# A change to a kernel

A Trainium2 kernel in raw Bass. Each change is traced through the code before it is run; then its result is given, and at the end why.

## The inputs

From the reference program:

~~~python
kernel_name = 'mk_vit_tower_d1_tok_img256_r4_5ad12a'
~~~

The reference program's inputs, by name, type and shape:

~~~text
x: float32 [2, 64, 64, 64]
L0_tok_bases: float32 [64, 3]
L0_tok_W_spline: float32 [64, 192]
L0_tok_b_spline: float32 [64]
L0_tok_W_base: float32 [64, 64]
L0_tok_b_base: float32 [64]
L0_attn_g: float32 []
L0_attn_W_uv: float32 [64, 384]
L0_attn_b_uv: float32 [384]
L0_attn_gamma: float32 [2, 128]
L0_attn_beta: float32 [2, 128]
L0_attn_W_o: float32 [128, 64]
L0_attn_b_o: float32 [64]
L0_ffn_ln1_w: float32 [64]
L0_ffn_ln2_w: float32 [64]
L0_ffn_wq: float32 [64, 64]
L0_ffn_wk: float32 [32, 64]
L0_ffn_wv: float32 [32, 64]
L0_ffn_wo: float32 [64, 64]
L0_ffn_router_w: float32 [8, 64]
L0_ffn_w1: float32 [8, 170, 64]
L0_ffn_w2: float32 [8, 64, 170]
L0_ffn_w3: float32 [8, 170, 64]
~~~

## The kernel

This version passes the check below. Parts that the changes do not touch are left out, as marked.

~~~python
from contextlib import ExitStack
import numpy as np
import concourse.bass as bass
from concourse import mybir
F32 = mybir.dt.float32
F32R = mybir.dt.float32r
BF16 = mybir.dt.bfloat16
ALU = mybir.AluOpType
ACT = mybir.ActivationFunctionType
AX = mybir.AxisListType
P = 128
BATCH, SEQ, C = 2, 4096, 64
TILES = BATCH * SEQ // P
BT = SEQ // P
CH = 512
CT = CH // P
CHUNKS = SEQ // CH
# ... lines 18 to 24 left out
NE, TOPK, EHID = 8, 2, 170
HIDDEN = NE * EHID
HM = -(-HIDDEN // P)
LN_EPS, RMS_EPS, NORM_EPS = 1e-5, 1e-6, 1e-5
def bcast(ap, axis, n):
    a = ap.unsqueeze(axis)
    shape = list(a.shape)
    shape[axis] = n
    return a.broadcast_to(shape)
class Chain:
    def __init__(self, eng, sem):
        self.eng, self.sem, self.n, self.base = eng, sem, 0, None
    def then(self, ins):
        ins.then_inc(self.sem, 1)
        self.n += 1
    def ready(self):
        self.eng.wait_ge(self.sem, self.n if self.base is None else self.base + self.n)
# ... lines 42 to 55 left out
        first = self.of(per) + start
        return slice(first, first + size) if self.i is None else bass.ds(first, size)
class Scope:
    def __init__(self, nc, ctx, tag):
        self.nc, self.ctx, self.tag = nc, ctx, tag
    def sb(self, name, shape, dt=F32):
        return self.ctx.enter_context(self.nc.sbuf_tensor(f"{self.tag}.{name}", shape, dt))
    def ps(self, name, shape, dt=F32):
        return self.ctx.enter_context(self.nc.psum_tensor(f"{self.tag}.{name}", shape, dt))
    def sem(self, name):
        return self.ctx.enter_context(self.nc.semaphore(f"{self.tag}.{name}"))
# ... lines 67 to 69 left out
        self.arrived = m.sem("arrived")
# ... lines 71 to 73 left out
        self.count = 16 * len(transfers)
# ... lines 75 to 95 left out
    d["routed"] = nc.dram_tensor("routed", (NE, BATCH * SEQ), F32, kind="Internal").ap()
    weights = Weights(Scope(nc, ctx, "cw"),
                   {"wraw": [P, QKV],
                    "woraw": [P, C], "ln1": [P, 1],
                    "cos": [P, BT, HD],
                    "sin": [P, BT, HD],
                    "inv_std": [P, TILES],
# ... lines 103 to 108 left out
    weights.routed = d["routed"]
    return weights
def token_embedding(nc, d, H, XC, scale, ident, next_weights):
    W = 1024
# ... lines 113 to 120 left out
        warm = m.sb("warm", [P, 1])
# ... lines 122 to 128 left out
        spread = m.sb("spread", [P, TILES])
# ... lines 130 to 151 left out
        dve_chain = m.sem("dve_chain")
# ... lines 153 to 173 left out
            def take_rows(n):
                for half in range(2):
                    act.wait_ge(hT_ready, 2 * n + half + 1)
                    if n >= 2:
                        act.wait_ge(h_ready, n - 1)
                    act.activation(hT[:, n % 2, half, :], pC[:, half, :], ACT.Copy).then_inc(hT_made, 1)
# ... lines 180 to 204 left out
            def turn(n):
                pe.wait_ge(hT_made, 2 * n + 2)
                if n >= 2:
                    pe.wait_ge(h_made, n - 1)
                for t in range(WT):
                    half, col = divmod(t * P, HALF)
                    last = pe.transpose(pH[:, n % 2, t * C:(t + 1) * C], hT[:, n % 2, half, col:col + P], ident[0:C, 0:C])
                last.then_inc(h_ready, 1)
# ... lines 213 to 274 left out
PAIRS = BT // 2
# ... lines 276 to 282 left out
    last = BATCH * CHUNKS
    jobs = [[] for _ in range(ALL_PAIRS + 1)]
# ... lines 285 to 301 left out
        first = c * PAIRS
# ... lines 303 to 320 left out
def gated_attention(nc, H, XC, scale, ident, weights):
    PLAN = gated_plan()
    SLOTS = 3
    BLOCKS_ALL = BATCH * CHUNKS
    TURNS = [job for _, _, jobs in PLAN for job in jobs if job[0] in ("rows", "base", "query", "gate", "value")]
    TURN = {job: i for i, job in enumerate(TURNS)}
    TAKEN = [sum((other[0] == "rows") == (job[0] == "rows") for other in TURNS[:i + 1]) for i, job in enumerate(TURNS)]
# ... lines 328 to 335 left out
        warm = m.sb("warm", [P, 1])
# ... lines 337 to 342 left out
        pair = m.sb("pair", [P, 2, CT, 2 * C])
# ... lines 344 to 360 left out
        apart, spread = xf[:, 0, :], xf[:, 1, :]
        pS = m.ps("pS", [P, 4, 512])
        pO = m.ps("pO", [P, 512])
        pY = m.ps("pY", [P, 512])
# ... lines 365 to 370 left out
        pair_made = m.sem("pair_made")
        turn_ready = m.sem("turn_ready")
        taken_by_act = m.sem("taken_by_act")
        taken_by_dve = m.sem("taken_by_dve")
# ... lines 375 to 389 left out
        y_ready = m.sem("y_ready")
# ... lines 391 to 394 left out
        dve_chain = m.sem("dve_chain")
        pool_chain = m.sem("pool_chain")
        block = ctx.enter_context(nc.Block())
        def wait_taken(eng, i):
            eng.wait_ge(taken_by_dve if TURNS[i][0] == "rows" else taken_by_act, TAKEN[i])
        def wait_ready(eng, job):
            eng.wait_ge(turn_ready, TURN[job] + 1)
# ... lines 402 to 408 left out
            def turn_free(job):
                if TURN[job] >= 2:
                    wait_taken(pe, TURN[job] - 2)
# ... lines 412 to 627 left out
            def take_rows(n):
                wait_ready(dve, ("rows", n))
                if n >= CHUNKS:
                    for kind in ("value", "query", "gate"):
                        wait_ready(dve, (kind, n - CHUNKS))
                dve.tensor_copy(xT[:, n % CHUNKS, :], bank(("rows", n))).then_inc(taken_by_dve, 1)
# ... lines 634 to 726 left out
        dve_chain = m.sem("dve_chain")
# ... lines 728 to 757 left out
TG = BT // 16
# ... lines 759 to 782 left out
    last = len(BLOCKS)
    size = [len(units_of(n)) for n in range(last)]
    jobs = [[[] for _ in range(size[n])] for n in range(last)]
# ... lines 786 to 823 left out
    for u, kind in ((4, "margin"), (5, "exponentials"), (6, "probabilities"), (8, "compare"), (9, "compare"), (10, "count"),
                    (11, "count"), (12, "count"), (14, "choose"), (15, "choose"), (17, "weights")):
# ... lines 826 to 828 left out
    last = len(BLOCKS)
    raw = [(n, u) for n in range(last) for u in range(len(units_of(n)))]
    jobs = causal_jobs()
# ... lines 832 to 846 left out
TURNED = ("rows", "out", "y", "wo", "project", "keys", "query", "shift", "route", "weights")
def turned_by_dve(job):
    return job[0] in ("out", "y", "wo") or job[0] == "rows" and not 0 < job[1] < FIRST and job[1] < 2 * CHUNKS
def turned_in_output(job):
    return job[0] == "project" and job[1] < FIRST
def causal_attention(nc, X2, inv_rms, ident, identb, masks, weights):
    PLAN = causal_plan()
    TURNS = [job for _, _, jobs in PLAN for job in jobs if job[0] in TURNED]
    TURN = {job: i for i, job in enumerate(TURNS)}
    TAKEN = [sum(turned_by_dve(other) == turned_by_dve(job) for other in TURNS[:i + 1]) for i, job in enumerate(TURNS)]
    SCALED_AT = {p: i + 1 for i, p in enumerate(args[0] for _, _, jobs in PLAN for kind, *args in jobs
                                                if kind == "scaled" or kind == "split" and FIRST <= args[0] < 2 * CHUNKS)}
    LASTN = len(BLOCKS) - 1
    ALL = before_block(LASTN + 1)
    with ExitStack() as ctx:
# ... lines 862 to 868 left out
        warm = m.sb("warm", [P, 2])
        hx = m.sb("hx", [P, CT, C])
        pair = m.sb("pair", [P, 2, CT, 2 * C])
# ... lines 872 to 874 left out
        turned = m.sb("turned", [P, CT, NH + NKV, HD])
# ... lines 876 to 901 left out
        rboth = m.sb("rboth", [P, 2 * NE], F32R)
        both = m.sb("both", [P, BT, 2, NE])
        logits = m.sb("logits", [P, BT, NE])
        prob = m.sb("prob", [P, BT, NE])
# ... lines 906 to 910 left out
        wT = m.sb("wT", [P, TG, P])
# ... lines 912 to 920 left out
        pair_made = m.sem("pair_made")
        turn_ready = m.sem("turn_ready")
        taken_by_act = m.sem("taken_by_act")
        taken_by_dve = m.sem("taken_by_dve")
# ... lines 925 to 942 left out
        dve_chain = m.sem("dve_chain")
# ... lines 944 to 948 left out
        router_made = m.sem("router_made")
        margin_made = m.sem("margin_made")
        exp_made = m.sem("exp_made")
# ... lines 952 to 960 left out
        def wait_taken(eng, i):
            eng.wait_ge(taken_by_dve if turned_by_dve(TURNS[i]) else taken_by_act, TAKEN[i])
        def wait_ready(eng, job):
            eng.wait_ge(turn_ready, TURN[job] + 1)
# ... lines 965 to 1010 left out
            def turn_free(job):
                same = [i for i, other in enumerate(TURNS[:TURN[job]]) if turned_in_output(other) == turned_in_output(job)]
                if same:
                    wait_taken(pe, same[-1])
            def turn_rows(p):
                turn_free(("rows", p))
                pe.wait_ge(pair_made, p + 1)
                for t in range(CT):
                    last = pe.transpose(pX[:, t * P:(t + 1) * P], pair[:, p % 2, t, :], ident[:])
                last.then_inc(turn_ready, 1)
# ... lines 1021 to 1054 left out
            def route(c):
                turn_free(("route", c))
                wait_taken(pe, TURN["rows", 2 * CHUNKS + c])
                pe.wait_ge(router_made, 1)
                for t in range(CT):
                    last = pe.matmul(pX[:, t * 2 * NE:(t + 1) * 2 * NE], xT[:, c % 2, t * P:(t + 1) * P], rboth[:],
                                     start=True, stop=True)
                last.then_inc(turn_ready, 1)
            def turn_weights():
                turn_free(("weights", 0))
                pe.wait_ge(weights_turnable, 1)
                for g in range(TG):
                    last = pe.transpose(pX[:, g * P:(g + 1) * P], turned_weights[:, g].rearrange("p e t -> p (e t)"), ident[:])
                last.then_inc(turn_ready, 1)
# ... lines 1069 to 1074 left out
            def turn_y(n):
                turn_free(("y", n))
                pe.wait_ge(y_made, n + 1)
                for t in range(CT):
                    last = pe.transpose(pX[:, t * P:(t + 1) * P], ypair[:, t, :], ident[:])
                last.then_inc(turn_ready, 1)
# ... lines 1081 to 1200 left out
            def store_weights():
                wait_taken(sp, TURN["weights", 0])
                for e in range(NE):
                    sp.dma_start(weights.routed[e, 0:SEQ].rearrange("(g t p) -> t g p", t=16, p=P),
                                 wT[e * 16:(e + 1) * 16, :, :]).then_inc(routed_stored, 16)
# ... lines 1206 to 1234 left out
            def take_rows(p):
                wait_ready(act, ("rows", p))
                if p >= 2 * CHUNKS + 2:
                    wait_ready(act, ("route", p - 2 * CHUNKS - 2))
                elif p >= 2:
                    wait_ready(act, ("project", p - 2))
                act.activation(xT[:, p % 2, :], pX[:], ACT.Copy).then_inc(taken_by_act, 1)
            def take_route(c):
                wait_ready(act, ("route", c))
                act.activation(both[:, c * CT:(c + 1) * CT, :, :].rearrange("p t w e -> p (t w e)"), pX[:, 0:CT * 2 * NE],
                               ACT.Copy).then_inc(taken_by_act, 1)
            def take_weights():
                wait_ready(act, ("weights", 0))
                act.activation(wT[:].rearrange("p g t -> p (g t)"), pX[:, 0:TG * P], ACT.Copy).then_inc(taken_by_act, 1)
# ... lines 1249 to 1251 left out
            def exponentials():
                act.wait_ge(margin_made, 1)
                act.activation(prob[:], logits[:], ACT.Exp).then_inc(exp_made, 1)
# ... lines 1255 to 1313 left out
        def _(pool):
            chain = Chain(pool, pool_chain)
            def split(p):
                b, c, tiles = chunk_of(p)
# ... lines 1318 to 1338 left out
            def scaled(p):
                b, c, tiles = chunk_of(p)
# ... lines 1341 to 1362 left out
        def _(dve):
# ... lines 1364 to 1377 left out
            def take_rows(p):
                wait_ready(dve, ("rows", p))
                dve.tensor_copy(xT[:, p % 2, :], pX[:]).then_inc(taken_by_dve, 1)
# ... lines 1381 to 1426 left out
            def mean_squares():
                dve.wait_ge(sums_made, CHUNKS)
                dve.tensor_scalar(mean_square[:], inv_rms[:, 0:BT], 1.0 / C, RMS_EPS, ALU.mult, ALU.add).then_inc(mean_made, 1)
# ... lines 1430 to 1432 left out
            def router():
                rraw = weights["rraw"]
                chain.then(dve.tensor_scalar(rraw[:], rraw[:], weights["ln2"][:, 0:1], None, ALU.mult))
                chain.ready()
                chain.then(dve.tensor_copy(rboth[:, 0:NE], rraw[:]))
                chain.ready()
                dve.tensor_tensor(rboth[:, NE:2 * NE], rraw[:], rboth[:, 0:NE].bitcast(F32),
                                  ALU.subtract).then_inc(router_made, 1)
            def margin():
                wait_taken(dve, TURN["route", CHUNKS - 1])
                chain.then(dve.tensor_tensor(logits[:], both[:, :, 0, :], both[:, :, 1, :], ALU.add))
                chain.ready()
                chain.then(dve.tensor_reduce(top[:], logits[:], AX.X, ALU.max))
                chain.ready()
                dve.tensor_tensor(logits[:], logits[:], bcast(top[:], 2, NE), ALU.subtract).then_inc(margin_made, 1)
            def probabilities():
                dve.wait_ge(exp_made, 1)
                chain.then(dve.tensor_reduce(top[:], prob[:], AX.X, ALU.add))
                chain.ready()
                chain.then(dve.reciprocal(top[:], top[:]))
                chain.ready()
                chain.then(dve.tensor_tensor(prob[:], prob[:], bcast(top[:], 2, NE), ALU.mult))
                chain.ready()
            def compare(part):
# ... lines 1457 to 1465 left out
            def count_gaps(part):
                for gap in (2 + 2 * part, 3 + 2 * part):
                    chain.ready()
                    for count, part_of in ((ahead, slice(gap, NE)), (behind, slice(0, NE - gap))):
                        chain.then(dve.tensor_tensor(count[:, :, part_of], count[:, :, part_of],
                                                     no_less[:, gap - 1, :, 0:NE - gap], ALU.add))
            def choose(part):
# ... lines 1473 to 1481 left out
                else:
# ... lines 1483 to 1486 left out
                    dve.tensor_tensor(turned_weights[:].rearrange("p g e t -> p g t e"),
                                      prob[:].rearrange("p (g t) e -> p g t e", t=16),
                                      bcast(top[:], 2, NE).rearrange("p (g t) e -> p g t e", t=16),
                                      ALU.mult).then_inc(weights_turnable, 1)
            for now, raws, jobs in PLAN:
# ... lines 1492 to 1495 left out
                for kind, *args in jobs:
# ... lines 1497 to 1517 left out
                    elif kind == "probabilities":
                        probabilities()
                    elif kind == "compare":
                        compare(*args)
                    elif kind == "count":
# ... lines 1523 to 1529 stand in the diff
        ms = m.sb("ms", [P, TILES])
        root = m.sb("root", [P, TILES])
        ms_made = m.sem("ms_made")
# ... lines 1533 to 1535 left out
        def _(act):
# ... lines 1537 to 1539 left out
        def _(dve):
            dve.tensor_scalar(ms[:], squares[:], 1.0 / C, RMS_EPS, ALU.mult, ALU.add).then_inc(ms_made, 1)
# ... lines 1542 to 1546 left out
        rows = min(P, HIDDEN - m * P)
        out.append((rows, m * P // EHID, (m * P + rows - 1) // EHID + 1))
    return out
def routing_rows(k):
    rows = min(P, HIDDEN - k * P)
    out = []
    for e in range(k * P // EHID, (k * P + rows - 1) // EHID + 1):
        first, end = max(k * P, e * EHID) - k * P, min(k * P + rows, (e + 1) * EHID) - k * P
        whole = (end - first) // 16 * 16
        if whole:
            out.append((e, first, first + whole))
# ... lines 1558 to 1563 stand in the diff
    RING = 14
    A_BANKS, B_BANKS, SLOTS = 2, 3, 4
# ... lines 1566 to 1578 stand in the diff
        return 2 * j + i, k
    def last_of(n, k):
        return (n // 2 * HM + k) * 2 + 1
    def reduced_with(n, first):
# ... lines 1583 to 1588 left out
    with ExitStack() as ctx:
        m = Scope(nc, ctx, "ex")
        w1hi, w1lo, w3hi, w3lo, w2 = weights
        rraw = m.sb("rraw", [P, NE])
        rboth = m.sb("rboth", [P, 2 * NE], F32R)
# ... lines 1594 to 1602 stand in the diff
        no_less = m.sb("no_less", [P, NE - 1, BT, NE])
# ... lines 1604 to 1617 stand in the diff
        pB = m.ps("pB", [P, B_BANKS, 512])
        pY = m.ps("pY", [P, 2, 512])
# ... lines 1620 to 1642 stand in the diff
        b_ready = m.sem("b_ready")
        act1_made = m.sem("act1_made")
        part_made = m.sem("part_made")
        hidden_by_dve = m.sem("hidden_by_dve")
# ... lines 1647 to 1669 stand in the diff
                eng.wait_ge(reduced, reduced_with(n, k // 2 * 2))
        @block.sync
        def _(sp):
            rows = out.rearrange("b (t p) c -> p (b t) c", p=P)
            def store_rows(j):
# ... lines 1675 to 1757 stand in the diff
                    last = pe.matmul(pB[0:rows, g % B_BANKS, :], w[:, cols], rhs, start=w is w3hi, stop=w is w3lo)
                last.then_inc(b_ready, 1)
            def reduce_pair(n, k):
                hidden_ready(pe, last_of(n, k + 1))
                if k == 0:
                    if n >= 2:
# ... lines 1764 to 1770 stand in the diff
                                     skip_group_check=True)
                last.then_inc(reduced, 1)
            def reduce_last(n):
# ... lines 1774 to 1776 left out
                for j in range(2):
                    last = pe.matmul(pY[j * C:(j + 1) * C, n % 2, j * width:(j + 1) * width],
                                     w2[0:rows, int(starts[k]):int(starts[k]) + C],
                                     hidden[0:rows, (last_of(n, k) - 1 + n % 2) % RING, j * width:(j + 1) * width],
# ... lines 1781 to 1799 stand in the diff
                        for own in (n - 1, n):
                            for first in GROUPS[k]:
                                if first == HM - 1:
# ... lines 1803 to 1835 stand in the diff
                act.wait_ge(a_ready, g + 1)
                if g >= SLOTS:
                    hidden_ready(act, g - SLOTS)
                act.activation(act1[0:rows, g % SLOTS, :], pA[0:rows, g % A_BANKS, :], ACT.Silu).then_inc(act1_made, 1)
# ... lines 1840 to 1852 stand in the diff
        @block.gpsimd
        def _(pool):
            for g in range(ALL):
                n, k = place(g)
                if k == 0:
                    tiles = slice(n * CT, (n + 1) * CT)
                    pool.tensor_tensor(H[:, tiles, :], H[:, tiles, :], X3[:, tiles, :], ALU.add).then_inc(x3_added, 1)
# ... lines 1860 to 1863 left out
                pool.wait_ge(part_made, g + 1)
                reusable(pool, g)
                pool.tensor_tensor(hidden[0:rows, g % RING, :], part[0:rows, g % SLOTS, :], act1[0:rows, g % SLOTS, :],
                                   ALU.mult).then_inc(hidden_by_pool, 1)
        @block.vector
        def _(dve):
            chain = Chain(dve, dve_chain)
            def split(n):
# ... lines 1872 to 1897 stand in the diff
                chain.ready()
                chain.then(dve.tensor_tensor(prob[:], prob[:], bcast(total[:], 2, NE), ALU.mult))
                chain.ready()
            def compare():
# ... lines 1902 to 1909 left out
            def count_gaps(gaps):
                for gap in gaps:
                    chain.ready()
# ... lines 1913 to 1920 stand in the diff
                chain.then(dve.tensor_tensor(rank[:], rank[:], bcast(limit[:], 1, BT), ALU.is_lt))
                chain.ready()
                chain.then(dve.tensor_tensor(prob[:], prob[:], rank[:], ALU.mult))
                chain.ready()
                chain.then(dve.tensor_reduce(total[:], prob[:], AX.X, ALU.add))
                chain.ready()
                chain.then(dve.tensor_scalar(total[:], total[:], 1e-9, None, ALU.add))
# ... lines 1928 to 1969 stand in the diff
                if n % 2 == 0:
                    dve.wait_ge(wb_in[k], 16 * len(routing_rows(k)) * (n // 2 + 1))
# ... lines 1972 to 1974 left out
                dve.tensor_tensor(part[0:rows, g % SLOTS, :], pB[0:rows, g % B_BANKS, :], wb[0:rows, k, n % 2 * CH:(n % 2 + 1) * CH],
                                  ALU.mult).then_inc(part_made, 1)
            def multiply(g):
# ... lines 1978 to 1980 left out
                dve.wait_ge(part_made, g + 1)
                reusable(dve, g)
                dve.tensor_tensor(hidden[0:rows, g % RING, :], part[0:rows, g % SLOTS, :], act1[0:rows, g % SLOTS, :],
                                  ALU.mult).then_inc(hidden_by_dve, 1)
# ... lines 1985 to 1995 stand in the diff
                if 1 <= g <= ALL and (g - 1) % HM in BY_DVE:
                    multiply(g - 1)
# ... lines 1998 to 2013 stand in the diff
        m = Scope(nc, ctx, "all")
        H = m.sb("H", [P, TILES, C])
        XC = m.sb("XC", [P, TILES, C])
        scale = m.sb("scale", [P, TILES])
        ident = m.sb("ident", [P, P])
# ... lines 2019 to 2022 left out
        with nc.Block() as block:
            @block.sync
            def _(sp):
                sp.dma_start(ident[:], d["ident"]).then_inc(consts_in, 16)
                sp.dma_start(rawmasks[:], d["masks"]).then_inc(consts_in, 16)
            @block.vector
            def _(dve):
# ... lines 2030 to 2032 left out
        with ExitStack() as early:
            weights = gated_weights(nc, early, d)
            token_embedding(nc, d, H, XC, scale, ident, weights)
            gated_attention(nc, H, XC, scale, ident, weights)
        with ExitStack() as middle:
            weights = causal_weights(nc, middle, d)
            normed_input(nc, XC, scale, weights)
            causal_attention(nc, XC, scale, ident, identb, masks, weights)
        with ExitStack() as late:
            r = Scope(nc, late, "moe")
            fT = r.sb("fT", [P, BATCH * SEQ], F32R)
            weight = r.sb("weight", [P, TILES, NE])
            split = [r.sb(name, [P, HIDDEN], F32R) for name in ("w1hi", "w1lo", "w3hi", "w3lo")]
            w2 = r.sb("w2", [P, sum(e1 - e0 for _, e0, e1 in hidden_blocks()) * C])
            weights = (*split, w2)
# ... lines 2048 to 2050 left out
    rows = np.ascontiguousarray(w2.transpose(0, 2, 1)).reshape(HIDDEN, C)
    parts = []
    for k, (n, e0, e1) in enumerate(hidden_blocks()):
# ... lines 2054 to 2072 left out
def kernel(x, L0_tok_bases, L0_tok_W_spline, L0_tok_b_spline, L0_tok_W_base, L0_tok_b_base, L0_attn_g,
# ... lines 2074 to 2081 left out
    wb = np.asarray(L0_tok_W_base)
# ... lines 2083 to 2109 left out
~~~

## The check

Each version is built for the chip and then run in the instruction-level simulator with its race detector on. The run must end, and the outputs must be finite and agree with the reference within bounds. A version can fail by a data race, a semaphore race, a deadlock, NaN or inf, wrong values, a read of memory that it has not written, or a refusal by the build. The simulator fills memory that was never written with NaN and refuses most reads of bytes that still belong to an earlier tile.

## Change 1, to the kernel above

~~~diff
--- before.py
+++ after.py
@@ -1523,7 +1523,7 @@
                         count_gaps(*args)
                     elif kind == "choose":
                         choose(*args)
-RANK_AT = (12, 14, 16, 18, 20)
+RANK_AT = (33, 35, 37, 39, 41, 43)
 def routing(nc, d, X3, squares, ident, fT, weight, expert_weights):
     with ExitStack() as ctx:
         m = Scope(nc, ctx, "ro")
@@ -1558,6 +1558,14 @@
         if first + whole < end:
             out.append((e, first + whole, end))
     return out
+def expert_turns(last):
+    turns = [[] for _ in range(last)]
+    for n in range(2, BATCH * CHUNKS):
+        turns[2 * n - 2].append(("rows", n))
+        if n >= CHUNKS:
+            turns[2 * n - 1].append(("route", n))
+    turns[RANK_AT[-1] + 2].append(("weights", 1))
+    return turns
 def experts(nc, d, H, X3, fT, weight, weights, out):
     LAG = 4
     BY_DVE = (2, 6, 10)
@@ -1566,13 +1574,19 @@
     N = BATCH * CHUNKS
     ALL = N * HM
     GROUPS = {3: (0, 2), 7: (4, 6), HM - 1: (8, 10)}
-    PAIR_SLOTS = 4
-    TURN_SLOTS = 4
+    PAIR_SLOTS = 2
     TG = BT // 16
     blocks = hidden_blocks()
     starts = np.cumsum([0] + [(e1 - e0) * C for _, e0, e1 in blocks])
     segments = [(k, *s) for k in range(HM) for s in routing_rows(k)]
-    wd = nc.dram_tensor("wd", (NE, BATCH * SEQ), F32, kind="Internal").ap()
+    wd = d["routed"]
+    END = ALL + LAG + 6
+    TURNED_AT = expert_turns(END)
+    for n in range(N):
+        TURNED_AT[(n // 2 + 1) * 2 * HM + LAG + 1 + 2 * (n % 2)].append(("y", n))
+    TURNS = [("rows", 0), ("rows", 1)] + [job for jobs in TURNED_AT for job in jobs]
+    TURN = {job: i for i, job in enumerate(TURNS)}
+    TAKEN = [sum((other[0] == "y") == (job[0] == "y") for other in TURNS[:i + 1]) for i, job in enumerate(TURNS)]
     def place(g):
         jk, i = divmod(g, 2)
         j, k = divmod(jk, HM)
@@ -1594,9 +1608,9 @@
         limit = m.sb("limit", [P, NE])
         ln2 = m.sb("ln2", [P, 1])
         warm = m.sb("warm", [P, 2])
-        flat = m.sb("flat", [P, 2, CT, C])
-        logits = m.sb("logits", [P, BT, NE])
-        halves = m.sb("halves", [P, BT, NE])
+        flat = m.sb("flat", [P, CT, C])
+        pair = m.sb("pair", [P, PAIR_SLOTS, CT, 2 * C])
+        both = m.sb("both", [P, BT, 2, NE])
         top = m.sb("top", [P, BT])
         prob = m.sb("prob", [P, BT, NE])
         total = m.sb("total", [P, BT])
@@ -1604,14 +1618,14 @@
         ahead = m.sb("ahead", [P, BT, NE])
         behind = m.sb("behind", [P, BT, NE])
         rank = m.sb("rank", [P, BT, NE])
-        turned = m.sb("turned", [P, BATCH, TG, NE, 16])
-        wT = m.sb("wT", [P, BATCH, TG, P])
+        logits = rank
+        turned = m.sb("turned", [P, TG, NE, 16])
+        wT = m.sb("wT", [P, TG, P])
         wb = m.sb("wb", [P, HM, 2 * CH])
         act1 = m.sb("act1", [P, SLOTS, CH])
         part = m.sb("part", [P, SLOTS, CH])
         hidden = m.sb("hidden", [P, RING, CH])
         raw1, raw3 = (hidden[:, k:k + 3, :].rearrange("p k n -> p (k n)")[:, 0:HIDDEN] for k in (0, 3))
-        pair = hidden[:, 6:6 + PAIR_SLOTS, :].rearrange("p s (t c) -> p s t c", c=2 * C)
         yT = m.sb("yT", [P, 2, CH])
         ident = m.sb("ident", [P, P])
         pA = m.ps("pA", [P, A_BANKS, 512])
@@ -1620,23 +1634,22 @@
         pT = m.ps("pT", [P, 512])
         ident_in = m.sem("ident_in")
         router_in = m.sem("router_in")
-        expert_weights_in = m.sem("expert_weights_in")
+        w1_in = m.sem("w1_in")
+        w3_in = m.sem("w3_in")
+        w2_in = m.sem("w2_in")
         warm_made = m.sem("warm_made")
         router_made = m.sem("router_made")
         pair_made = m.sem("pair_made")
-        rows_ready = m.sem("rows_ready")
-        fT_made = m.sem("fT_made")
-        logits_ready = m.sem("logits_ready")
-        logits_taken = m.sem("logits_taken")
+        turn_ready = m.sem("turn_ready")
+        taken_by_act = m.sem("taken_by_act")
+        taken_by_dve = m.sem("taken_by_dve")
         margin_made = m.sem("margin_made")
         exp_made = m.sem("exp_made")
         whi_made = m.sem("whi_made")
         wlo_made = m.sem("wlo_made")
         turned_made = m.sem("turned_made")
-        wT_ready = m.sem("wT_ready")
-        wT_made = m.sem("wT_made")
         w2_made = m.sem("w2_made")
-        wd_stored = [m.sem(f"wd_stored{i}") for i in range(BATCH)]
+        wd_stored = m.sem("wd_stored")
         wb_in = [m.sem(f"wb_in{k}") for k in range(HM)]
         x3_added = m.sem("x3_added")
         a_ready = m.sem("a_ready")
@@ -1647,23 +1660,23 @@
         hidden_by_pool = m.sem("hidden_by_pool")
         reduced = m.sem("reduced")
         yT_made = m.sem("yT_made")
-        y_ready = m.sem("y_ready")
-        first_added = m.sem("first_added")
         out_made = m.sem("out_made")
         stored = m.sem("stored")
         dve_chain = m.sem("dve_chain")
         block = ctx.enter_context(nc.Block())
-        turn_banks = [pA[:, 0, :], pA[:, 1, :], pB[:, 0, :], pB[:, 1, :]]
-        logit_banks = [pT[:], pY[:, 1, :]]
+        def wait_taken(eng, i):
+            eng.wait_ge(taken_by_dve if TURNS[i][0] == "y" else taken_by_act, TAKEN[i])
+        def wait_ready(eng, job):
+            eng.wait_ge(turn_ready, TURN[job] + 1)
         def hidden_ready(eng, g):
             if by_dve(g):
                 eng.wait_ge(hidden_by_dve, by_dve(g))
             eng.wait_ge(hidden_by_pool, by_pool(g))
-        def store_weights(eng, b, first, end):
-            eng.wait_ge(wT_made, b + 1)
-            for e in range(first, end):
-                eng.dma_start(wd[e, b * SEQ:(b + 1) * SEQ].rearrange("(g t p) -> t g p", t=16, p=P),
-                              wT[e * 16:(e + 1) * 16, b, :, :]).then_inc(wd_stored[b], 16)
+        def store_weights(eng):
+            wait_taken(eng, TURN["weights", 1])
+            for e in range(NE):
+                eng.dma_start(wd[e, SEQ:2 * SEQ].rearrange("(g t p) -> t g p", t=16, p=P),
+                              wT[e * 16:(e + 1) * 16, :, :]).then_inc(wd_stored, 16)
         def reusable(eng, g):
             if g >= RING:
                 n, k = place(g - RING)
@@ -1675,83 +1688,80 @@
                 tiles = slice(2 * j * CT, 2 * (j + 1) * CT)
                 sp.wait_ge(out_made, 2 * j + 2)
                 sp.dma_start(rows[:, tiles, :], H[:, tiles, :]).then_inc(stored, 16)
+            def spread(j, k):
+                for _, e, first, end in (segment for segment in segments if segment[0] == k):
+                    sp.dma_start(wb[first:end, k, :],
+                                 wd[e, j * 2 * CH:(j + 1) * 2 * CH].partition_broadcast(end - first)).then_inc(wb_in[k], 16)
             sp.dma_start(ident[:], d["ident"]).then_inc(ident_in, 16)
             for top_half in (0, C):
+                sp.dma_start(ln2[top_half:top_half + C, :], d["ln2_w"]).then_inc(w1_in, 16)
+                sp.dma_start(raw1[top_half:top_half + C, :], d["w1"]).then_inc(w1_in, 16)
+            for top_half in (0, C):
+                sp.dma_start(raw3[top_half:top_half + C, :], d["w3"]).then_inc(w3_in, 16)
+            for k in range(4):
+                spread(0, k)
+            sp.dma_start(w2[:], d["w2"]).then_inc(w2_in, 16)
+            for k in range(4, HM):
+                spread(0, k)
+            for top_half in (0, C):
                 sp.dma_start(rraw[top_half:top_half + C, :], d["router"]).then_inc(router_in, 16)
-                sp.dma_start(ln2[top_half:top_half + C, :], d["ln2_w"]).then_inc(router_in, 16)
             sp.dma_start(limit[:], d["limit"]).then_inc(router_in, 16)
-            for top_half in (0, C):
-                sp.dma_start(raw1[top_half:top_half + C, :], d["w1"]).then_inc(expert_weights_in, 16)
-                sp.dma_start(raw3[top_half:top_half + C, :], d["w3"]).then_inc(expert_weights_in, 16)
-            sp.dma_start(w2[:], d["w2"]).then_inc(expert_weights_in, 16)
-            store_weights(sp, 0, 0, NE)
-            for j in range(N // 2):
-                if j % (CHUNKS // 2) == 0:
-                    sp.wait_ge(wd_stored[j // (CHUNKS // 2)], 16 * NE)
+            for j in range(1, N // 2):
+                if j == N // 4:
+                    sp.wait_ge(wd_stored, 16 * NE)
                 for k in range(HM):
-                    if j:
-                        sp.wait_ge(part_made, last_of(2 * j - 2, k) + 1)
-                    for _, e, first, end in (segment for segment in segments if segment[0] == k):
-                        sp.dma_start(wb[first:end, k, :],
-                                     wd[e, j * 2 * CH:(j + 1) * 2 * CH].partition_broadcast(end - first)).then_inc(wb_in[k], 16)
-                    if j == 2 and k == 0:
-                        store_weights(sp, 1, 0, NE)
-                    if j and k == HM - 1:
+                    sp.wait_ge(part_made, last_of(2 * j - 2, k) + 1)
+                    spread(j, k)
+                    if j == 3 and k == 2:
+                        store_weights(sp)
+                    if k == HM - 1:
                         store_rows(j - 1)
             store_rows(N // 2 - 1)
             sp.wait_ge(stored, 16 * N // 2)
         @block.tensor
         def _(pe):
-            def turn(n):
+            def turn_free(job):
+                if TURN[job]:
+                    wait_taken(pe, TURN[job] - 1)
+            def turn_rows(n):
+                turn_free(("rows", n))
                 pe.wait_ge(pair_made, n + 1)
-                if n >= TURN_SLOTS:
-                    pe.wait_ge(fT_made, n + 1 - TURN_SLOTS)
                 for t in range(CT):
-                    last = pe.transpose(turn_banks[n % TURN_SLOTS][:, t * P:(t + 1) * P], pair[:, n % PAIR_SLOTS, t, :],
-                                        ident[:])
-                last.then_inc(rows_ready, 1)
+                    last = pe.transpose(pT[:, t * P:(t + 1) * P], pair[:, n % PAIR_SLOTS, t, :], ident[:])
+                last.then_inc(turn_ready, 1)
             def route(n):
-                b, c = divmod(n, CHUNKS)
-                pe.wait_ge(fT_made, n + 1)
+                turn_free(("route", n))
+                wait_taken(pe, TURN["rows", n])
+                pe.wait_ge(router_made, 1)
                 for t in range(CT):
-                    tile = c * CT + t
-                    last = pe.matmul(logit_banks[b][:, tile * 2 * NE:(tile + 1) * 2 * NE],
-                                     fT[:, (n * CT + t) * P:(n * CT + t + 1) * P], rboth[:], start=True, stop=True)
-                last.then_inc(logits_ready, 1)
-            def turn_weights(b):
-                pe.wait_ge(turned_made, b + 1)
-                if b:
-                    pe.wait_ge(wT_made, b)
+                    last = pe.matmul(pT[:, t * 2 * NE:(t + 1) * 2 * NE], fT[:, (n * CT + t) * P:(n * CT + t + 1) * P],
+                                     rboth[:], start=True, stop=True)
+                last.then_inc(turn_ready, 1)
+            def turn_weights():
+                turn_free(("weights", 1))
+                pe.wait_ge(turned_made, 1)
                 for g in range(TG):
-                    last = pe.transpose(pT[:, g * P:(g + 1) * P], turned[:, b, g, :, :].rearrange("p e t -> p (e t)"),
-                                        ident[:])
-                last.then_inc(wT_ready, 1)
+                    last = pe.transpose(pT[:, g * P:(g + 1) * P], turned[:, g, :, :].rearrange("p e t -> p (e t)"), ident[:])
+                last.then_inc(turn_ready, 1)
             pe.wait_ge(ident_in, 16)
-            turn(0)
-            turn(1)
-            pe.wait_ge(router_made, 1)
-            for n in range(2, CHUNKS + 2):
-                if n < CHUNKS:
-                    turn(n)
-                route(n - 2)
-            turn_weights(0)
-            turn(CHUNKS)
-            turn(CHUNKS + 1)
-            for n in range(CHUNKS + 2, N + 2):
-                if n < N:
-                    turn(n)
-                route(n - 2)
-            pe.wait_ge(wlo_made, 2)
+            turn_rows(0)
+            turn_rows(1)
             def project(g):
                 n, k = place(g)
                 rows = blocks[k][0]
                 cols = slice(k * P, k * P + rows)
                 rhs = fT[:, n * CH:(n + 1) * CH]
+                if k == 0:
+                    wait_taken(pe, TURN["rows", n])
+                if g == 0:
+                    pe.wait_ge(wlo_made, 1)
                 if g >= A_BANKS:
                     pe.wait_ge(act1_made, g + 1 - A_BANKS)
                 for w in (w1hi, w1lo):
                     last = pe.matmul(pA[0:rows, g % A_BANKS, :], w[:, cols], rhs, start=w is w1hi, stop=w is w1lo)
                 last.then_inc(a_ready, 1)
+                if g == 0:
+                    pe.wait_ge(wlo_made, 2)
                 if g >= B_BANKS:
                     pe.wait_ge(part_made, g + 1 - B_BANKS)
                 for w in (w3hi, w3lo):
@@ -1764,7 +1774,6 @@
                         pe.wait_ge(yT_made, n - 1)
                     else:
                         pe.wait_ge(w2_made, 1)
-                        pe.wait_ge(logits_taken, BATCH)
                 for j in range(2):
                     last = pe.matmul(pY[j * C:(j + 1) * C, n % 2, :], w2[:, int(starts[k + j]):int(starts[k + j]) + C],
                                      hidden[:, (last_of(n, k + j) - 1 + n % 2) % RING, :], start=k == 0, stop=False,
@@ -1781,19 +1790,14 @@
                                      start=False, stop=True, skip_group_check=True)
                 last.then_inc(reduced, 1)
             def turn_y(n):
+                turn_free(("y", n))
                 pe.wait_ge(yT_made, n + 1)
-                if n:
-                    pe.wait_ge(out_made, n)
-                else:
-                    pe.wait_ge(wT_made, BATCH)
                 for t in range(CT):
                     last = pe.transpose(pT[:, t * P:(t + 1) * P], yT[:, n % 2, t * P:(t + 1) * P], ident[:])
-                last.then_inc(y_ready, 1)
-            for g in range(ALL + LAG + 5):
+                last.then_inc(turn_ready, 1)
+            for g in range(END):
                 if g < ALL:
                     project(g)
-                if g == RANK_AT[-1] + 2:
-                    turn_weights(1)
                 if LAG <= g < ALL + LAG and g % 2 == (LAG + 1) % 2:
                     n, k = place(g - LAG)
                     if k in GROUPS:
@@ -1803,33 +1807,38 @@
                                     reduce_last(own)
                                 else:
                                     reduce_pair(own, first)
-                for i in range(2):
-                    if g >= 2 * HM + LAG + 1 + 2 * i and (g - LAG - 2 - 2 * i) % (2 * HM) == 2 * HM - 1:
-                        turn_y((g - LAG - 2 - 2 * i) // (2 * HM) * 2 + i)
+                for kind, n in TURNED_AT[g]:
+                    if kind == "rows":
+                        turn_rows(n)
+                    elif kind == "route":
+                        route(n)
+                    elif kind == "weights":
+                        turn_weights()
+                    else:
+                        turn_y(n)
         @block.scalar
         def _(act):
             act.wait_ge(warm_made, 1)
-            act.activation(warm[:, 1:2], warm[:, 0:1], ACT.Exp)
+            act.activation(warm[:, 1:2], warm[:, 0:1], ACT.Silu)
             def take_rows(n):
-                act.wait_ge(rows_ready, n + 1)
-                act.activation(fT[:, n * CH:(n + 1) * CH], turn_banks[n % TURN_SLOTS], ACT.Copy).then_inc(fT_made, 1)
-            def exponentials(b):
-                act.wait_ge(margin_made, b + 1)
+                wait_ready(act, ("rows", n))
+                act.activation(fT[:, n * CH:(n + 1) * CH], pT[:], ACT.Copy).then_inc(taken_by_act, 1)
+            def take_route(n):
+                wait_ready(act, ("route", n))
+                tiles = slice((n - CHUNKS) * CT, (n - CHUNKS + 1) * CT)
+                act.activation(both[:, tiles, :, :].rearrange("p t w e -> p (t w e)"), pT[:, 0:CT * 2 * NE],
+                               ACT.Copy).then_inc(taken_by_act, 1)
+            def exponentials():
+                act.wait_ge(margin_made, 1)
                 act.activation(prob[:], prob[:], ACT.Exp).then_inc(exp_made, 1)
-            def take_weights(b):
-                act.wait_ge(wT_ready, b + 1)
-                act.activation(wT[:, b, :, :].rearrange("p g t -> p (g t)"), pT[:, 0:TG * P], ACT.Copy).then_inc(wT_made, 1)
-            for n in range(CHUNKS):
-                take_rows(n)
-            exponentials(0)
-            act.wait_ge(expert_weights_in, 80)
-            act.wait_ge(router_in, 80)
-            for raw, hi in ((raw1, w1hi), (raw3, w3hi)):
+            def take_weights():
+                wait_ready(act, ("weights", 1))
+                act.activation(wT[:].rearrange("p g t -> p (g t)"), pT[:, 0:TG * P], ACT.Copy).then_inc(taken_by_act, 1)
+            take_rows(0)
+            take_rows(1)
+            for raw, hi, arrived, count in ((raw1, w1hi, w1_in, 64), (raw3, w3hi, w3_in, 32)):
+                act.wait_ge(arrived, count)
                 act.activation(hi[:], raw, ACT.Copy, scale=ln2[:, 0:1]).then_inc(whi_made, 1)
-            take_weights(0)
-            for n in range(CHUNKS, N):
-                take_rows(n)
-            exponentials(1)
             def silu(g):
                 n, k = place(g)
                 rows = blocks[k][0]
@@ -1840,13 +1849,20 @@
             def take_y(n):
                 act.wait_ge(reduced, reduced_with(n, GROUPS[HM - 1][-1]))
                 if n >= 2:
-                    act.wait_ge(y_ready, n - 1)
+                    wait_ready(act, ("y", n - 2))
                 act.activation(yT[:, n % 2, :], pY[:, n % 2, :], ACT.Copy).then_inc(yT_made, 1)
             for g in range(ALL + LAG + 3):
                 if g < ALL:
                     silu(g)
-                if g == RANK_AT[-1] + 2:
-                    take_weights(1)
+                for kind, n in TURNED_AT[g]:
+                    if kind == "rows":
+                        take_rows(n)
+                    elif kind == "route":
+                        take_route(n)
+                    elif kind == "weights":
+                        take_weights()
+                if g == RANK_AT[0] + 1:
+                    exponentials()
                 for i in range(2):
                     if g >= 2 * HM + LAG + i and (g - LAG - 1 - i) % (2 * HM) == 2 * HM - 1:
                         take_y((g - LAG - 1 - i) // (2 * HM) * 2 + i)
@@ -1872,26 +1888,25 @@
                 tiles = slice(n * CT, (n + 1) * CT)
                 own = pair[:, n % PAIR_SLOTS, :, :]
                 if n >= PAIR_SLOTS:
-                    dve.wait_ge(rows_ready, n + 1 - PAIR_SLOTS)
-                chain.then(dve.tensor_tensor(flat[:, n % 2, :, :], X3[:, tiles, :], bcast(weight[:, tiles, 0], 2, C),
+                    wait_ready(dve, ("rows", n - PAIR_SLOTS))
+                if n:
+                    dve.wait_ge(pair_made, n)
+                chain.then(dve.tensor_tensor(flat[:], X3[:, tiles, :], bcast(weight[:, tiles, 0], 2, C),
                                              ALU.mult))
                 chain.ready()
-                chain.then(dve.tensor_copy(own[:, :, 0:C].bitcast(F32R), flat[:, n % 2, :, :]))
-                chain.ready()
-                dve.tensor_tensor(own[:, :, C:2 * C], flat[:, n % 2, :, :], own[:, :, 0:C],
+                chain.then(dve.tensor_copy(own[:, :, 0:C].bitcast(F32R), flat[:]))
+                chain.ready()
+                dve.tensor_tensor(own[:, :, C:2 * C], flat[:], own[:, :, 0:C],
                                   ALU.subtract).then_inc(pair_made, 1)
-            def margin(b):
-                dve.wait_ge(logits_ready, (b + 1) * CHUNKS)
-                both = logit_banks[b].rearrange("p (t w e) -> p t w e", w=2, e=NE)
-                chain.then(dve.tensor_copy(halves[:], both[:, :, 0, :]))
-                chain.ready()
-                dve.tensor_tensor(logits[:], both[:, :, 1, :], halves[:], ALU.add).then_inc(logits_taken, 1)
-                dve.wait_ge(logits_taken, b + 1)
+            def margin():
+                wait_taken(dve, TURN["route", N - 1])
+                chain.then(dve.tensor_tensor(logits[:], both[:, :, 0, :], both[:, :, 1, :], ALU.add))
+                chain.ready()
                 chain.then(dve.tensor_reduce(top[:], logits[:], AX.X, ALU.max))
                 chain.ready()
                 dve.tensor_tensor(prob[:], logits[:], bcast(top[:], 2, NE), ALU.subtract).then_inc(margin_made, 1)
-            def probabilities(b):
-                dve.wait_ge(exp_made, b + 1)
+            def probabilities():
+                dve.wait_ge(exp_made, 1)
                 chain.then(dve.tensor_reduce(total[:], prob[:], AX.X, ALU.add))
                 chain.ready()
                 chain.then(dve.reciprocal(total[:], total[:]))
@@ -1913,8 +1928,7 @@
                     for count, part_of in ((ahead, slice(gap, NE)), (behind, slice(0, NE - gap))):
                         chain.then(dve.tensor_tensor(count[:, :, part_of], count[:, :, part_of],
                                                      no_less[:, gap - 1, :, 0:NE - gap], ALU.add))
-            def choose(b):
-                tiles = slice(b * BT, (b + 1) * BT)
+            def choose():
                 chain.ready()
                 chain.then(dve.tensor_tensor(rank[:], ahead[:], behind[:], ALU.subtract))
                 chain.ready()
@@ -1928,42 +1942,31 @@
                 chain.ready()
                 chain.then(dve.reciprocal(total[:], total[:]))
                 chain.ready()
-                chain.then(dve.tensor_tensor(weight[:, tiles, :], prob[:], bcast(total[:], 2, NE), ALU.mult))
-                chain.ready()
-                dve.tensor_copy(turned[:, b, :, :, :].rearrange("p g e t -> p g t e"),
-                                weight[:, tiles, :].rearrange("p (g t) e -> p g t e", t=16)).then_inc(turned_made, 1)
+                dve.tensor_tensor(turned[:].rearrange("p g e t -> p g t e"), prob[:].rearrange("p (g t) e -> p g t e", t=16),
+                                  bcast(total[:], 2, NE).rearrange("p (g t) e -> p g t e", t=16),
+                                  ALU.mult).then_inc(turned_made, 1)
             dve.memset(warm[:, 0:1], 0.0).then_inc(warm_made, 1)
             split(0)
             split(1)
-            split(2)
-            dve.wait_ge(router_in, 80)
-            chain.then(dve.tensor_scalar(rraw[:], rraw[:], ln2[:, 0:1], None, ALU.mult))
-            chain.ready()
-            chain.then(dve.tensor_copy(rboth[:, 0:NE], rraw[:]))
-            chain.ready()
-            dve.tensor_tensor(rboth[:, NE:2 * NE], rraw[:], rboth[:, 0:NE].bitcast(F32), ALU.subtract).then_inc(router_made, 1)
-            for n in range(3, CHUNKS):
-                split(n)
-            margin(0)
-            probabilities(0)
-            compare()
-            count_gaps(range(2, NE))
-            choose(0)
-            for n in range(CHUNKS, CHUNKS + 2):
-                split(n)
-            dve.wait_ge(expert_weights_in, 80)
             for i, (raw, hi, lo) in enumerate(((raw1, w1hi, w1lo), (raw3, w3hi, w3lo))):
                 dve.wait_ge(whi_made, i + 1)
                 dve.scalar_tensor_tensor(out=lo[:], in0=raw, scalar=ln2[:, 0:1], in1=hi[:].bitcast(F32),
                                          op0=ALU.mult, op1=ALU.subtract).then_inc(wlo_made, 1)
-            for n in range(CHUNKS + 2, N):
-                split(n)
-            for k, (rows, e0, e1) in enumerate(blocks):
-                if e1 - e0 == 2:
-                    s = int(starts[k])
-                    last = dve.tensor_tensor(w2[:, s:s + C], w2[:, s:s + C], w2[:, s + C:s + 2 * C], ALU.add)
-            last.then_inc(w2_made, 1)
-            margin(1)
+            def sum_down():
+                dve.wait_ge(w2_in, 16)
+                for k, (rows, e0, e1) in enumerate(blocks):
+                    if e1 - e0 == 2:
+                        s = int(starts[k])
+                        last = dve.tensor_tensor(w2[:, s:s + C], w2[:, s:s + C], w2[:, s + C:s + 2 * C], ALU.add)
+                last.then_inc(w2_made, 1)
+            def router():
+                dve.wait_ge(router_in, 48)
+                chain.then(dve.tensor_scalar(rraw[:], rraw[:], ln2[:, 0:1], None, ALU.mult))
+                chain.ready()
+                chain.then(dve.tensor_copy(rboth[:, 0:NE], rraw[:]))
+                chain.ready()
+                dve.tensor_tensor(rboth[:, NE:2 * NE], rraw[:], rboth[:, 0:NE].bitcast(F32),
+                                  ALU.subtract).then_inc(router_made, 1)
             def scale(g):
                 n, k = place(g)
                 rows = blocks[k][0]
@@ -1985,11 +1988,14 @@
             def finish(n):
                 tiles = slice(n * CT, (n + 1) * CT)
                 y = pT[:].rearrange("p (t c) -> p t c", c=2 * C)
-                dve.wait_ge(y_ready, n + 1)
+                wait_ready(dve, ("y", n))
                 dve.wait_ge(x3_added, n + 1)
-                dve.tensor_tensor(H[:, tiles, :], y[:, :, 0:C], H[:, tiles, :], ALU.add).then_inc(first_added, 1)
-                dve.wait_ge(first_added, n + 1)
-                dve.tensor_tensor(H[:, tiles, :], y[:, :, C:2 * C], H[:, tiles, :], ALU.add).then_inc(out_made, 1)
+                chain.then(dve.tensor_tensor(H[:, tiles, :], y[:, :, 0:C], H[:, tiles, :], ALU.add))
+                chain.ready()
+                chain.then(dve.tensor_tensor(H[:, tiles, :], y[:, :, C:2 * C], H[:, tiles, :], ALU.add))
+                chain.ready()
+                dve.sem_inc(taken_by_dve, 1)
+                dve.sem_inc(out_made, 1)
             for g in range(ALL + LAG + 6):
                 if g < ALL:
                     scale(g)
@@ -1998,16 +2004,24 @@
                 for i in range(2):
                     if g >= 2 * HM + LAG + 2 + 2 * i and (g - LAG - 3 - 2 * i) % (2 * HM) == 2 * HM - 1:
                         finish((g - LAG - 3 - 2 * i) // (2 * HM) * 2 + i)
+                if g == 1:
+                    sum_down()
+                elif g == 8:
+                    router()
+                if g % 2 == 0 and g // 2 + 2 < N:
+                    split(g // 2 + 2)
                 if g == RANK_AT[0]:
-                    probabilities(1)
+                    margin()
                 elif g == RANK_AT[1]:
+                    probabilities()
+                elif g == RANK_AT[2]:
                     compare()
-                elif g == RANK_AT[2]:
+                elif g == RANK_AT[3]:
                     count_gaps(range(2, 5))
-                elif g == RANK_AT[3]:
+                elif g == RANK_AT[4]:
                     count_gaps(range(5, NE))
-                elif g == RANK_AT[4]:
-                    choose(1)
+                elif g == RANK_AT[5]:
+                    choose()
 _OUT = ("out", (BATCH, SEQ, C))
 def program(nc, d, out):
     with ExitStack() as ctx:
~~~

### Trace

1. Hunks in order.
 - `RANK_AT` becomes six later steps.
 - `expert_turns` is new.
 - `experts` setup: `wd = d["routed"]`, PAIR_SLOTS 2, and the `TURNED_AT`/`TURN`/`TAKEN` tables.
 - Buffers: `flat` is halved, `pair` gets its own tensor, `both` replaces `logits`/`halves`, `logits = rank`, and `turned`/`wT` cover one batch.
 - Semaphores: `turn_ready`, `taken_by_act`, `taken_by_dve`, `w1_in`, `w3_in`, `w2_in` and one `wd_stored`.
 - SP: loads are reordered and `spread` is added.
 - PE: rows, route, weights and y all go through `pT`; `wlo_made` waits move into `project`.
 - ACT: Silu warm-up, `take_route`, and takes inside the main loop.
 - DVE: `split` from n = 2 on, `margin`, `sum_down` and `router` move into the loop; `finish` ends with two `sem_inc`.

2. Constants. HIDDEN = 1360, so HM = 11, N = 16, ALL = 176, END = 186. Rows n (2..15) stand at g = 2n-2 (2..28), route n (8..15) at 2n-1 (15..29), weights at 43+2 = 45. y n stands at (n//2+1)*22+5+2(n%2): 27, 29, 49, 51, and last 183. The removed test gave g = 27+22m and 29+22m, so these match. 183 < 186. ACT reads `TURNED_AT[g]` to 182 and ignores y, so no take is lost.

3. Does the order of increments match `TURN`? PE walks `TURNED_AT[g]` in list order, after the two prologue rows. At g=27 the list is route 14, then y 0; at 29 it is route 15, then y 1. `TURNS` is flattened from the same lists. Each turn increments `turn_ready` once on its last matrix instruction, and the Trainium skill's TensorE page states that matmuls complete in program order. `TAKEN` counts y and non-y separately, matching DVE and ACT. The counts agree.

4. `pT` is one bank with three users. Every turn calls `turn_free`, which waits for the take of job TURN-1. Example: rows 15 at PE g=28 waits for y 0 in `taken_by_dve`. `finish(0)` runs at DVE g=28 after `scale(28)`, which needs `project(28)`, and PE issues that before `turn_rows(15)`. No cycle there. y 1 at g=29 waits for ACT's take of route 15, which follows `silu(29)`, whose project is already issued. Weights at 45 follow y 1, finished at DVE g=30. Readers wait for their own turn, so no two engines meet in the bank.

5. Does `finish` signal early? The skill's PSUM page warns that a sequencer increment is not a completion signal. Here each add increments the chain, and `chain.ready()` precedes `dve.sem_inc(taken_by_dve, 1)` and `dve.sem_inc(out_made, 1)`. Both adds have completed by then, so the second read of `pT` and the write of H are covered. The last finish is at 184, inside DVE's range of 186.

6. `split`, first trips. `split(1)` waits `pair_made` 1 before overwriting `flat`, which the last subtract of `split(0)` read. `split(2)` at DVE g=0 waits rows 0, turned in PE's prologue, before reusing slot 0. A middle trip: `split(9)` at g=14 waits rows 7 from PE g=12. `split(15)` at g=26 waits rows 13 from PE g=24. PE takes rows n two steps after DVE makes them. One `flat` copy is enough.

7. Projection start. `project(0)` waits rows 0 taken, then `wlo_made` 1, then 2 before the w3 matmuls. DVE makes both after its two splits; ACT makes `hi` after its two prologue takes and waits of 64 (two ln2, two raw1) and 32 (two raw3). The counts match the DMAs. For n=2, k=0 at g=22 the rows were taken at g=2.

8. `raw1`/`raw3` still lie in hidden slots 0..5, and `reusable` does nothing for g < 14. Can hidden 0 be written while raw3 is read? The writers wait `part_made` 1, which needs `b_ready` 1, which PE issues after `wlo_made` 2. Both raws are finished by then. Slots 6..9 no longer hold pairs.

9. Removed waits. `logits_taken` guarded `pY` bank 1 and `fT_made` guarded `pA`/`pB`; neither kind of bank holds turns or logits now. `w2_made` comes from `sum_down` at DVE g=1 after `w2_in` 16, and the first reduction is at PE g = 7+4 = 11. `router_in` 48 is two rraw plus limit; ln2 arrived before `whi_made`, for which DVE already waited.

10. Routing of batch 1. `router_made` is at DVE g=8, and the first route at PE 15 also waits for its own rows. `margin` at 33 waits route 15 taken (ACT 29), so all 32 tiles of `both` are written. ACT's exponentials at 34 follow DVE's margin at 33; probabilities follow at 35. Does `logits = rank` clash? The last reader is margin's subtract, which increments `margin_made`; DVE waits `exp_made` before `choose` rewrites `rank`. That closes the alias. `choose` at 43 makes `turned`, PE turns it at 45, and ACT takes it at 45.

11. `wd`. `d["routed"]` has shape (NE, 8192). Batch 0 columns 0:4096 are written by causal attention's `store_weights`, which increments `routed_stored`; the line that waits for it is left out. In `experts`, j = 0..3 read columns 0:4096. SP stores 4096:8192 at j=3, k=2 after `part_made` 50, with weights taken at g=45. At j=4 it waits 128, the sum of eight DMAs, and reads from column 4096. Store and earlier reads touch disjoint columns. Each `wb_in[k]` refill follows `part_made` of the last reader.

12. Space. The change is flat -1024, pair +4096, logits and halves -2048, both +2048, turned -1024, wT -1024: +1024 bytes per partition. Visible late tensors: fT 32768, weight 2048, splits 21760, w2 4608 (18 pieces), H and XC 32768, scale and ident 768, giving 94720. `experts`: small ones about 200, flat 1024, pair 4096, both 2048, top and total 256, prob 1024, no_less 7168, ahead, behind and rank 3072, turned and wT 2048, wb 45056, act1 and part 16384, hidden 28672, yT 4096, ident 512: about 115656. The sum is about 210376 against about 212992. Masks and `identb` are left out, so the margin is thin and not settled by the page. PSUM stays at 2+3+2+1 = 8 banks.

13. New operands. `margin` adds two SBUF halves; `turned` takes the same rearranged broadcast form that causal `choose` uses, in SBUF with equal shapes. `take_route` copies 64 contiguous columns, 4*2*8. No GpSimd instruction gains a PSUM operand.

14. Weighing. The riskiest access is the shared `pT` with y read by DVE and the rest by ACT; `wait_taken(pe, TURN[job] - 1)` closes it. The order has no cycle at g = 27..30 or 33..45. What remains is unprinted: the space held by the masks and the wait on `routed_stored`. The forecast is a pass, with a build refusal for space the main alternative.

Verdict before the run: it passes the check (chance of passing: 76 in 100).

### Result

The version passed the check. It also gave the right result on a Trainium2 chip.

## Why change 1 passed

A near version failed with a data race:

~~~text
RaceCondition: Single-core race (core 0)
WRITE(ex.flat) without proper synchronization with prior op READ(ex.flat) which is DVE instruction #1698, but this WRITE is only synchronized with DVE instructions through #1697.
Prior Instruction I-25862 : DVE TensorTensor wait:S[ex.dve_chain]>=2 out=[dt.float32@ex.pair_set+64:[[1024, 128], [128, 4], [1, 64]]] in=[dt.float32@ex.flat_set:[[256, 128], [1, 256]], dt.float32@ex.pair_set:[[1024, 128], [128, 4], [1, 64]]] op=AluOpType.subtract  update:S[ex.pair_made]++1
[cut]
~~~

From that version to this one:

~~~diff
--- before.py
+++ after.py
@@ -1890,4 +1890,6 @@
                 if n >= PAIR_SLOTS:
                     wait_ready(dve, ("rows", n - PAIR_SLOTS))
+                if n:
+                    dve.wait_ge(pair_made, n)
                 chain.then(dve.tensor_tensor(flat[:], X3[:, tiles, :], bcast(weight[:, tiles, 0], 2, C),
                                              ALU.mult))
~~~

The pass holds most narrowly at `flat`, cut from two copies to one. `split(0)` ends with a subtract that reads `flat[:]` and increments `pair_made`, not the chain, so no later `chain.ready()` counts it. `split(1)` then opens by writing `flat`. With n = 1 it skips `wait_ready(dve, ("rows", n - PAIR_SLOTS))`, so only `dve.wait_ge(pair_made, n)` orders the write behind the read.

The near version lacks exactly those two lines. Its message names the pair by role: a WRITE of `ex.flat` after DVE instruction #1698, a subtract reading `flat` that waits `ex.dve_chain` >= 2 and updates `ex.pair_made`. That is `split(0)`'s third instruction; the writer, likely `split(1)`'s multiply, was ordered only through #1697. For n >= 2 the rows wait reaches back to split n-2 alone, so it does not cover the subtract of split n-1; for some n another wait between the two splits does, such as the router's chain waits before `split(6)` (not run).

In the kernel before the change `flat[:, n % 2, :, :]` alternated: a slot was rewritten only after the next split's chain waits on instructions issued behind that subtract.

The rule comes from the message: program order on DVE's queue does not order the write behind the read without a wait. The Trainium skill's VectorE page shows missing waits harming read-after-write; this is write-after-read, so harm on a chip is not run.

The trace in hindsight. The forecast was right. Step 6 decided it: it quoted the wait of `split(1)` on `pair_made` 1 before `flat` is overwritten, the very line the near version lacks. Recounting gives the same numbers: y turns at 27, 29 up to 183, last finish at 184, `part_made` 50, waits of 64, 32, 48 and 128, and a growth of 1024 bytes. Step 14 ranked `pT` as riskiest; that sharing also closes, but the near version broke at `flat`. Steps 11 and 12 rested on left-out lines (the `routed_stored` wait, the masks' space); the pass settles that the build fits and that the checker finds batch 0's routed weights in order.

To carry over. When a double buffer on one engine is cut to a single copy, check that a wait on the last reader's own semaphore or on that of a compute instruction issued behind it on that engine, or an explicit drain, stands before the next write, especially if that reader increments a semaphore other than the chain's.
